# A change to a kernel

A Trainium2 kernel in raw Bass. Each change is traced through the code before it is run; then its result is given, and at the end why.

## The inputs

From the reference program:

~~~python
kernel_name = 'mk_recurrent_d2_jaxref_r8_6fe09d'
~~~

The reference program's inputs, by name, type and shape:

~~~text
L0_attn_x: float32 [2, 512, 256]
L0_attn_norm_scale: float32 [256]
L0_attn_in_proj_w: float32 [256, 1284]
L0_attn_conv_weight: float32 [4, 512]
L0_attn_conv_bias: float32 [512]
L0_attn_A_log: float32 [4]
L0_attn_dt_bias: float32 [4]
L0_attn_D: float32 [512]
L0_attn_out_proj_w: float32 [512, 256]
L0_ffn_gate_w: float32 [8, 256]
L0_ffn_fc1_w: float32 [8, 704, 256]
L0_ffn_fc2_w: float32 [8, 704, 256]
L0_ffn_proj_w: float32 [8, 256, 704]
L1_attn_Wq: float32 [2048, 256]
L1_attn_Wk: float32 [512, 256]
L1_attn_Wv: float32 [512, 256]
L1_attn_Wo: float32 [256, 2048]
L1_ffn_gamma: float32 [256]
L1_ffn_beta: float32 [256]
L1_ffn_weight: float32 [256, 256]
L1_ffn_bias: float32 [256]
L1_ffn_alpha: float32 [256]
~~~

## The kernel

This version passes the check below. Parts that the changes do not touch are left out, as marked.

~~~python
import concourse.bass as bass
from concourse import mybir
from contextlib import ExitStack
F32 = mybir.dt.float32
F32R = mybir.dt.float32r
BF16 = mybir.dt.bfloat16
U32 = mybir.dt.uint32
I32 = mybir.dt.int32
P = 128
BATCH, SEQ, C = 2, 512, 256
T = BATCH * SEQ
NT = T // P
TB = SEQ // P
KC = C // P
HALF = SEQ
DI, NH = 512, 4
NCH = DI // P
PROJ = 2 * DI + NH + 2 * P
DT0 = 2 * DI
B0, C0 = DT0 + NH, DT0 + NH + P
TAPS = 4
E, I = 8, 704
FULL = I // P
TAIL = I - FULL * P
NTAIL = E * TAIL // P
WM = 3 * C
FC2, PJ = C, 2 * C
H, KVH, HD = 32, 8, 64
GQ = H // KVH
GW = GQ * HD + 2 * HD
NR = GQ + 1
PAIRS = BATCH * GQ // 2
NCOL = P * TB * (TB + 1) // 2
PARAMS = {}
_at = 0
for _n, _k in (("norm_scale", KC), ("conv_w", NCH * TAPS), ("conv_b", NCH), ("D", NCH), ("dt_bias", NH),
               ("A_log", NH), ("gamma", KC), ("beta", KC), ("bias", KC), ("alpha", KC), ("gate_w", KC * E)):
    PARAMS[_n] = (_at, _k)
    _at += _k
NPARAM = _at
NCONST = 3 * P + E
NCOMB = E + NTAIL
NJ = 2 * T // P + E - 1
SLOTS = NJ * P
HC = FULL + 1
MASKED = -1e30
PROJS = [("ssm", m) for m in range(NCH)] + [("B", 0), ("C", 0)] + [("gate", m) for m in range(NCH)]
POFF = [P * j * (j + 1) // 2 for j in range(TB)]
SCORES = [[(0, 3, 0)], [(0, 2, 0), (0, 0, 3 * P)], [(0, 1, 0), (1, 1, 2 * P)], [(1, 3, 0)], [(1, 2, 0), (1, 0, 3 * P)]]
MASKS = [(3 * P, 3 * P), (2 * P, 2 * P), (P, 0), (3 * P, 3 * P), (2 * P, 2 * P)]
HEADS_AT = (3, 5)
TURNED = [[(0, 0, 0)], [(0, 1, 0), (0, 3, 3 * P)], [(1, 0, 0)], [(1, 1, 0), (1, 3, 3 * P)], [(0, 2, 0), (1, 2, 2 * P)]]
STEPS = 5 * PAIRS
LAG = 6
TO_V = 2
def schedule(kind):
    own = [(14, 0, "VO", 0, 0), (1, 8, "Kh", 1, 0), (2, 6, "Kl", 1, 0)]
    for r in range(PAIRS):
        for k in range(5):
            n = 5 * r + k
            own += [(n, 2, "S", r, k), (n, 4, "E", r, k), (n + LAG, 3, "T", r, k), (n + LAG + TO_V, 5, "A", r, k)]
        for h in range(2):
            own += [(5 * r + HEADS_AT[h], 5, "N", r, h)]
        own += [(5 * r + 4 + LAG + TO_V + 1, 1, "O", r, 0)]
    for b in range(BATCH):
        own += [(10 * b + 2, 8, "Vh", b, 0), (10 * b + 3, 8, "Vl", b, 0)]
        for m in range(KC):
            own += [(10 * b + 9 + LAG + TO_V + 3 + m, 8.5, "W", b * KC + m, 0)]
    def half(i, n, slow):
        z = [(n, 8, "Q", i, 0), (n + 1, 8, "Q", i, 1), (n + 1, 8, "r", i, 0), (n + 2, 8, "r", i, 1), (n + 3, 6, "a", i, 0),
             (n + 4, 6, "a", i, 1), (n + 5, 8, "h", i, 0)]
        return z + [(n + 6, 6, "l", i, 0), (n + 6 + slow, 6, "l", i, 1)]
    ready = [(11, 8, "Kh", 2, 0), (12, 6, "Kl", 2, 0)]
    if kind == "first":
        ready += [(0, 7, "KW", 0, 0), (3, 0, "VQ", 0, 0)] + half(1, 0, 1) + half(2, 7, 0) + half(3, 13, 0)
        for b in range(BATCH):
            n = 3 + 7 * b
            for k in range(2):
                ready += [(n + k, 8.2, "Kq", b, k), (n + k + 1, 8.2, "Kr", b, k), (n + k + 4, 6.2, "Ka", b, k)]
        ready += [(2, 8.4, "F", 0, 0), (5, 8.4, "F", 1, 0)]
        for k in range(KC * BATCH):
            ready += [(16 + k // 2, 8.4, "G", k, 0)]
    else:
        ready += [(0, 1, "VQ", 0, 0)] + half(2, 3, 0) + half(3, 13, 0)
    ends = [(4 + 2 * n, 8.6, "Z", n, 0) for n in range(KC * BATCH)]
    lists = {"first": [(own, False), (ready, False)], "middle": [(own, True), (own, False), (ready, False)],
             "last": [(own, True), (own, False)], "tail": [(own, True), (ends, False)]}[kind]
    picked = [(n - late * STEPS, p, late, op, i, k) for at, late in lists for n, p, op, i, k in at if (n >= STEPS) == late]
    return [z[2:] for z in sorted(picked, key=lambda z: z[:2])]
Q_MOVES = 4 * 16 * GQ
K_MOVES = 4 * 16
def layered_kernel(nc, x, params, consts, select, rope, w_in, w_out, w_moe, w_moe_tail, w_qkv, w_o, w_sign, out):
    ALU = mybir.AluOpType
    ACT = mybir.ActivationFunctionType
    AX = mybir.AxisListType
    ctx = ExitStack()
    with ctx:
        def sem(name):
            return ctx.enter_context(nc.semaphore(name))
        def sb(name, shape, dt=F32, scope=ctx):
            return scope.enter_context(nc.sbuf_tensor(name, shape, dt))
        bank = [ctx.enter_context(nc.psum_tensor(f"bank{i}", [P, HALF], F32)) for i in range(8)]
        cst = sb("cst", [P, NCONST])
        ident, upto, after = cst[:, 0:P], cst[:, P:2 * P], cst[:, 2 * P:3 * P]
        expert_no = cst[:, 3 * P:3 * P + E]
        ones = sb("ones", [P, P])
        par = sb("par", [P, NPARAM])
        x_tok = sb("x_tok", [P, NT, C])
        xnT = sb("xnT", [P, KC, T])
        xnT_hi = sb("xnT_hi", [P, KC, T], F32R)
        xnT_lo = sb("xnT_lo", [P, KC, T], F32R)
        sT = sb("sT", [P, KC, T])
        stats = sb("stats", [P, NT, 6])
        mv = sb("mv", [P, NT, 2])
        sv = sb("sv", [P, 10, NT])
# ... lines 116 to 123 left out
        def col(name, i=0):
            return par[:, PARAMS[name][0] + i:PARAMS[name][0] + i + 1]
        def cols(name):
            return par[:, PARAMS[name][0]:PARAMS[name][0] + PARAMS[name][1]]
# ... lines 128 to 165 left out
        BT = sb("BT", [P, T], F32, s1)
        CT = sb("CT", [P, T], F32, s1)
# ... lines 168 to 213 left out
        g1T = xnT
        wq_raw = sb("wq_raw", [P, KC, GQ * HD], F32, s3)
        wq_hi = sb("wq_hi", [P, KC, GQ * HD], F32R, s3)
        wq_lo = sb("wq_lo", [P, KC, GQ * HD], F32R, s3)
        wo_raw = sb("wo_raw", [P, 2, C], F32, s3)
        wo_hi = sb("wo_hi", [P, 2, C], F32R, s3)
# ... lines 220 to 223 left out
        q_mix = kv_raw[:, :, :, :]
        q_hi = sb("q_hi", [P, 2, HALF], F32R, s3)
        q_lo = sb("q_lo", [P, 2, HALF], F32R, s3)
        qT = sb("qT", [P, BATCH, GQ, HALF], F32R, s3)
        k_exp = sb("k_exp", [P, HALF], F32, s3)
        kT = sb("kT", [P, BATCH, 2, HALF], F32R, s3)
# ... lines 230 to 240 left out
        def k_mix(r, b):
            if r == 0:
                return prob[:, b, :, :].rearrange("p h n -> p (h n)")[:, 0:4 * HALF].rearrange("p (i j n) -> p i j n", i=2, j=2)
            return v_all[:, b * TB:(b + 1) * TB, :].rearrange("p (i j) n -> p i j n", i=2)
        s3.close()
        x_sorted = nc.dram_tensor("x_sorted", (SLOTS, C), F32, kind="Internal").ap()
        slot_row = nc.dram_tensor("slot_row", (SLOTS, 1), U32, kind="Internal").ap()
        y_rows = nc.dram_tensor("y_rows", (2 * T + SLOTS, C), F32, kind="Internal").ap()
        k_rows = nc.dram_tensor("k_rows", (KVH, HD // 2, 2, T), F32, kind="Internal").ap()
        v_rows = nc.dram_tensor("v_rows", (T, KVH * HD), F32, kind="Internal").ap()
        def sems(names):
            return (sem(n) for n in names.split())
# ... lines 253 to 283 left out
        v_full, v_copied, kx_full, kx_roped, kadd_done, k_in, khi_done, klo_done, vhi_done, vlo_done = sems(
            "v_full v_copied kx_full kx_roped kadd_done k_in khi_done klo_done vhi_done vlo_done")
        qadd_done, qhi_done, qlo_done = sems("qadd_done qhi_done qlo_done")
        x_full = [sem(f"x{k}_full") for k in range(2)]
        x_roped = [sem(f"x{k}_roped") for k in range(2)]
        w_added = [sem(f"w{k}_added") for k in range(KC)]
        q_in = [sem(f"q_in{b}") for b in range(BATCH)]
        v_in = [sem(f"v_in{b}") for b in range(BATCH)]
        v_out = [sem(f"v_out{b}") for b in range(BATCH)]
        k_out = [sem(f"k_out{i}") for i in range(3)]
        score_full, max_ready, exp_done, rinv_ready, prob_ready, pt_full, phi_done, plo_done, av_done = sems(
            "score_full max_ready exp_done rinv_ready prob_ready pt_full phi_done plo_done av_done")
        ohi_done, olo_done, wo_full = sems("ohi_done olo_done wo_full")
        ends = {}
        def end_phase(eng):
            k = ends[eng.engine] = ends.get(eng.engine, 0) + 1
            eng.drain().then_inc(phase_done, 1)
            eng.wait_ge(phase_done, 5 * k)
        def stepper(eng, signal):
            n = [0]
            def then(ins):
                n[0] += 1
                ins.then_inc(signal, 1)
                eng.wait_ge(signal, n[0])
            return then
        vec = nc.vector
        TT, TS, STT = vec.tensor_tensor, vec.tensor_scalar, vec.scalar_tensor_tensor
# ... lines 311 to 313 left out
        def carried(c):
            return c - c // TB
        @block.sync
        def _(sp):
# ... lines 318 to 324 left out
            def load_wk(r, c, s, to):
                at = GQ * HD + s * HD // 2
                sp.dma_start(to.rearrange("p (g d) -> p g d", g=GQ),
                             w_qkv[r * GQ:(r + 1) * GQ, :, c, at:at + HD // 2].rearrange("g p d -> p g d")).then_inc(kv_in, 16)
            for i in range(2):
                for c in range(KC):
                    if i == 1:
                        sp.dma_start(kv_raw[:, i, c, :].rearrange("p (g d) -> p g d", d=HD),
                                     w_qkv[:, :, c, (GQ + i) * HD:(GQ + i + 1) * HD].rearrange("g p d -> p g d")).then_inc(kv_in, 16)
                    for s in range(2 * (1 - i)):
                        load_wk(0, c, s, kv_raw[:, 0, c, s * P:(s + 1) * P])
# ... lines 336 to 341 left out
            sp.wait_ge(owner_ready, 1)
            end_phase(sp)
            tails = w_moe_tail.rearrange("j p (b h q) -> j h p b q", h=2, q=TAIL)
            tail_rows = w_moe_tail.rearrange("j (h q) n -> j h q n", h=2)
            wv = w_moe.rearrange("(e i) p n -> e i p n", i=FULL)
            xr = x_sorted.rearrange("(j p) c -> p j c", p=P)
            def expert(j):
                s = j % 3
                e = sp.value_load(owner[0:1, j:j + 1], min_val=0, max_val=E - 1)
                if j > 2:
                    sp.wait_ge(row_full, j - 2)
                sp.dma_start(wm[:, s, :, :], wv[bass.ds(e, 1), :, :, :].rearrange("a i p n -> p (a i) n")).then_inc(expert_in[s], 16)
                for f in range(2):
                    sp.dma_start(wtl[:, s, :, f * TAIL:(f + 1) * TAIL],
                                 tails[bass.ds(e // 2, 1), bass.ds(e % 2, 1), :, 2 * f:2 * f + 2, :].rearrange(
                                     "a b p k q -> (a b p) k q")).then_inc(expert_in[s], 16)
                sp.dma_start(ptl[TAIL:P, s, :], tail_rows[bass.ds(e // 2, 1), bass.ds(e % 2, 1), :, PJ:WM].rearrange(
                    "a b q n -> (a b q) n")).then_inc(expert_in[s], 16)
            sp.wait_ge(sent, 4 * NT * 16)
            sp.wait_ge(pad_zero, 2)
            sp.dma_start(xg[:, 0:1, :], xr[:, 0:1, :]).then_inc(xg_in[0], 16)
            expert(0)
            sp.dma_start(xg[:, 1:4, :], xr[:, 1:4, :]).then_inc(xg_in[1], 16)
            expert(1)
            sp.dma_start(xg[:, 4:NJ, :], xr[:, 4:NJ, :]).then_inc(xg_in[2], 16)
            with nc.allow_non_contiguous_dma(reason="one index per row"):
                sp.dma_start(to_row[:, :], slot_row.rearrange("(j p) a -> p (j a)", p=P)).then_inc(to_row_in, 16)
            expert(2)
            sp.dma_start(wsg, w_sign).then_inc(l1_in, 16)
            sp.dma_start(rp, rope).then_inc(l1_in, 16)
            for j in range(3, NJ):
                expert(j)
            sp.wait_ge(wsign_ready, KC)
            sp.wait_ge(turns_full, 1)
            sp.wait_ge(wsT_full, 1)
            yv = y_rows[0:2 * T, :].rearrange("(k t p) c -> p k t c", k=2, p=P)
            for u in range(2):
                sp.wait_ge(row_out[u], (NJ + 1 - u) // 2 * 16)
            for n in range(NT // 2):
                for k in range(2):
                    sp.dma_start(gy[:, k, 2 * n:2 * n + 2, :], yv[:, k, 2 * n:2 * n + 2, :]).then_inc(pair_in[n], 16)
            end_phase(sp)
            def move_q(g, b):
                hh = g * 2 + b
                for src, done in ((q_hi, qhi_done), (q_lo, qlo_done)):
                    at = 0 if src is q_hi else 2
                    sp.wait_ge(done, hh + 1 if at == 0 else hh * 2 + 2)
                    if at == 0 and g > 0:
                        sp.wait_ge(score_full, g * STEPS + (b * 10 + 10 - STEPS))
                    for i in range(2):
                        for h in range(GQ):
                            sp.dma_start(qT[(at + i) * 32:(at + i + 1) * 32, b, h, :].bitcast(F32),
                                         src[h * 32:(h + 1) * 32, i, :].bitcast(F32)).then_inc(q_in[b], 16)
            def store_k(r, b):
                to = k_rows.rearrange("(r g) d i t -> r (g d) i t", r=2)[r, :, :, b * HALF:(b + 1) * HALF]
                sp.wait_ge(kadd_done, 4 * r + 2 * b + 2)
                sp.dma_start(to, k_mix(r, b)[:, :, 0, :]).then_inc(k_out[2 if r else b], 16)
            def spread_k(g, b):
                hh = g * 2 + b
                if hh > 0:
                    sp.wait_ge(klo_done, hh)
                for p in range(4):
                    src = k_rows[g, :, p % 2, b * HALF:(b + 1) * HALF] if g else k_mix(0, b)[0:32, p % 2, 0, :]
                    sp.dma_start(k_exp[p * 32:(p + 1) * 32, :], src).then_inc(k_in, 16)
            def load_v(g, b):
                if g > 0:
                    sp.wait_ge(vlo_done, g * 2 + (b - 1))
                src = v_rows.rearrange("(t p) (g d) -> g p t d", p=P, d=HD)
                sp.dma_start(v_exp[:, b * TB:(b + 1) * TB, :], src[g, :, b * TB:(b + 1) * TB, :]).then_inc(v_in[b], 16)
            def load_wq(g):
                if g > 0:
                    sp.wait_ge(wqlo_done, g)
                for c in range(KC):
                    src = w_qkv[g, :, c, 0:GQ * HD]
                    for s in range(2):
                        sp.dma_start(wq_raw[:, c, s * P:(s + 1) * P].rearrange("p (h d) -> p h d", h=GQ),
                                     src.rearrange("p (h s d) -> p s h d", s=2, d=HD // 2)[:, s, :, :]).then_inc(wq_in, 16)
            def load_wo(g):
                if g > 0:
                    sp.wait_ge(wolo_done, g)
                sp.dma_start(wo_raw[:, :, :], w_o[g, :, :, :]).then_inc(wo_in, 16)
            load_wq(0)
            load_wo(0)
            for c in range(KC):
                for s in range(2):
                    load_wk(1, c, s, wk_raw[:, c, s * P:(s + 1) * P])
            sp.wait_ge(kadd_done, 2)
            spread_k(0, 0)
            move_q(0, 0)
            store_k(0, 0)
            store_k(0, 1)
            spread_k(0, 1)
            load_wq(1)
            for b in range(BATCH):
                sp.wait_ge(v_copied, (b + 1) * TB)
                sp.dma_start(v_rows.rearrange("(t p) n -> p t n", p=P)[:, b * TB:(b + 1) * TB, :],
                             v_all[:, b * TB:(b + 1) * TB, :]).then_inc(v_out[b], 16)
# ... lines 439 to 453 left out
            def group(g, more):
                move_q(g, 1)
                spread_k(g + 1, 0)
                load_v(g + 1, 0)
                if more:
                    load_wq(g + 2)
                move_q(g + 1, 0)
                spread_k(g + 1, 1)
                load_v(g + 1, 1)
                load_wo(g + 1)
# ... lines 464 to 473 left out
        def _(dve):
            then = stepper(dve, vstep)
            def norm_stats(src, ready=None):
                for t in range(NT):
                    if ready:
                        ready(t)
                    ins = vec.bn_stats(stats[:, t, :], src[:, t, :])
                    ins.then_inc(stat_ready, 1)
                dve.wait_ge(stat_ready, NT * norms[0] + NT)
                for t in range(NT):
                    ins = vec.bn_aggr(mv[:, t, :], stats[:, t, :])
                    ins.then_inc(aggr_ready, 1)
                dve.wait_ge(aggr_ready, NT * norms[0] + NT)
                norms[0] += 1
            norms = [0]
            roots = [0]
            def rsqrt_asked(src, eps):
                TS(root_arg, src, eps, None, ALU.add).then_inc(var_ready, 1)
            def rsqrt_made(dst):
                roots[0] += 1
                dve.wait_ge(root_ready, roots[0])
                then(vec.reciprocal(dst, root))
                then(TT(sv[:, 3, :], root_arg, dst, ALU.mult))
                then(TT(sv[:, 3, :], sv[:, 3, :], dst, ALU.mult))
                then(TS(sv[:, 3, :], sv[:, 3, :], -0.5, 1.5, ALU.mult, ALU.add))
                then(TT(dst, dst, sv[:, 3, :], ALU.mult))
            def rsqrt(dst, src, eps):
                rsqrt_asked(src, eps)
                rsqrt_made(dst)
            root_arg, root = sv[:, 0, :], sv[:, 2, :]
# ... lines 504 to 512 left out
            then(TT(sv[:, 7, :], rstd, rrms, ALU.mult))
            for src, scale, ready in ((h_tok, sv[:, 7, :], h_ready), (xn_tok, rstd, xn_ready)):
                for t in range(NT):
                    TS(src[:, t, :], x_tok[:, t, :], mv[:, t, 0:1], scale[:, t:t + 1], ALU.subtract, ALU.mult).then_inc(ready, 1)
            for k in range(KC * BATCH):
                b, c = k // KC, k % KC
# ... lines 519 to 588 left out
            def weigh_experts():
                dve.wait_ge(e2_ready, 1)
                then(TS(pr[:, 2, :], pr[:, 1, :], 1.0, None, ALU.add))
                then(vec.reciprocal(pr[:, 3, :], pr[:, 2, :]))
                TT(pr[:, 4, :], pr[:, 1, :], pr[:, 3, :], ALU.mult).then_inc(pr_ready, 1)
# ... lines 594 to 608 left out
            def lower_y(c):
                ts = slice(c * P, (c + 1) * P)
                dve.wait_ge(y_hi_done, c + 1)
                TT(y_lo[:, c % 3, :, :], gate[:, :, ts], y_hi[:, c % 3, :, :].bitcast(F32), ALU.subtract).then_inc(y_lo_done, 1)
            def residual(n):
                dve.wait_ge(s_full, n + 1)
                TT(s_tok[:, 2 * n:2 * n + 2, :], bank[6 + n % 2][:, :].rearrange("p (t c) -> p t c", c=C),
                   xn_tok[:, 2 * n:2 * n + 2, :], ALU.add).then_inc(s_part, 1)
# ... lines 617 to 630 left out
            def scan_back(c):
# ... lines 632 to 637 left out
                if c % TB:
                    TT(state[:, :, :], state[:, :, :], added, ALU.add).then_inc(state_ready, 1)
                else:
                    vec.tensor_copy(state[:, :, :], added).then_inc(state_ready, 1)
                dve.wait_ge(dx_ready, c + 1)
                then(TT(dx[:, c % 2, :, :], yv, dx[:, c % 2, :, :], ALU.add))
                TT(gate[:, :, ts], dx[:, c % 2, :, :], gate[:, :, ts], ALU.mult).then_inc(y_ready, 1)
            for c in range(NT + 1):
# ... lines 646 to 651 left out
                if c == 1:
                    weigh_experts()
                if c > 5 and c % 2 == 0:
                    residual(c // 2 - 3)
            lower_y(NT - 1)
# ... lines 657 to 662 left out
            def rows(j):
                dve.wait_ge(row_full, j + 1)
                if j > 1:
                    dve.wait_ge(row_out[j % 2], j // 2 * 16)
                vec.tensor_copy(y_row[:, j % 2, :], bank[6][:, 0:C]).then_inc(row_taken, 1)
            def centre_signs():
                dve.wait_ge(l1_in, 32)
                for i, (s, at) in enumerate(((0, 0), (1, 0), (1, HD // 2))):
                    vec.tensor_copy(rp4[:, i, :, :, :], rp[:, :, s, at:at + HD // 2].unsqueeze(2).to_broadcast(
                        [P, TB, 4, HD // 2])).then_inc(rp4_ready, 1)
                then(vec.reduce_sum(wst[:, :, 0:1], wsg, axis=AX.X))
                then(TS(wst[:, :, 1:2], wst[:, :, 0:1], 1.0 / C, None, ALU.mult))
                for m in range(KC):
                    TS(wcen[:, m, :], wsg[:, m, :], wst[:, m, 1:2], None, ALU.subtract).then_inc(wcen_ready, 1)
                TT(ab[:, :], cols("alpha"), cols("bias"), ALU.mult).then_inc(ab_ready, 1)
# ... lines 678 to 693 left out
            def mixed_pair(n):
                dve.wait_ge(pair_in[n], 32)
                for t in (2 * n, 2 * n + 1):
                    then(TS(gy[:, 0, t, :], gy[:, 0, t, :], pr[:, 3, t:t + 1], None, ALU.mult))
                    STT(out=gate_y[:, t, :], in0=gy[:, 1, t, :], scalar=pr[:, 4, t:t + 1], in1=gy[:, 0, t, :], op0=ALU.mult,
                        op1=ALU.add).then_inc(mixed, 1)
            def add_pair(n):
                dve.wait_ge(sg_done, n + 1)
                xt2 = x_tok[:, 2 * n:2 * n + 2, :]
                TT(xt2, xt2, gate_y[:, 2 * n:2 * n + 2, :], ALU.add).then_inc(x_ready, 1)
# ... lines 704 to 715 left out
            def lower_norm(k):
                b, c = k // KC, k % KC
                cs = slice(b * HALF, (b + 1) * HALF)
                dve.wait_ge(hi_done, KC * BATCH + k + 1)
                TT(xnT_lo[:, c, cs], bank[k][:, :], xnT_hi[:, c, cs].bitcast(F32), ALU.subtract).then_inc(lo_done, 1)
            def rope_part(mix, x, k):
                TT(mix[:, 0, k, :], x, turns[:, k, :], ALU.mult)
                return TT(mix[:, 1, 1 - k, :], x, turns[:, 2 * (1 - k), :], ALU.mult)
            def rope_k(r, b, k, bk):
                dve.wait_ge(kx_full, 4 * r + 2 * b + k + 1)
                rope_part(k_mix(r, b), bk[:, :], k).then_inc(kx_roped, 1)
            def rope_q(hh, k):
                dve.wait_ge(x_full[k], hh + 1)
                if not (isinstance(hh, int) and hh == 0):
                    dve.wait_ge(qlo_done, hh * 2)
                rope_part(q_mix, bank[6 + k][:, :], k).then_inc(x_roped[k], 1)
            def attend(now, steps):
                for late, op, i, k in steps:
                    g = now - 1 if late else now
                    q = g * PAIRS + i
                    u = q * 5 + k
                    if op == "S":
                        bk = bank[(i + k) % 2]
                        dve.wait_ge(score_full, u + 1)
                        segs = SCORES[k]
                        if k == 2:
                            vec.tensor_reduce(out=nmax[:, i % 2, :, 1:2], in_=bk[:, :].rearrange("p (h n) -> p h n", h=2),
                                              op=ALU.max, axis=AX.X, negate=True).then_inc(max_ready, 1)
                        else:
                            for h, j, at in segs:
                                ins = vec.tensor_reduce(out=nmax[:, i % 2, h, j:j + 1], in_=bk[:, at:at + (j + 1) * P],
                                                        op=ALU.max, axis=AX.X, negate=True)
                            ins.then_inc(max_ready, 1)
# ... lines 749 to 770 left out
                    elif op == "Kr":
                        if k == 0:
                            dve.wait_ge(v_out[i], 16)
                        rope_k(1, i, k, bank[6 + k])
                    elif op == "F" and i == 0:
                        dve.wait_ge(tr_full, 3 * KC * BATCH)
                        norm_stats(xn1)
# ... lines 778 to 792 left out
            lower_norm(2)
            dve.wait_ge(qhi_done, 1)
            TT(q_lo[:, :, :], q_mix[:, :, 0, :], q_hi[:, :, :].bitcast(F32), ALU.subtract).then_inc(qlo_done, 2)
            lower_norm(3)
            for k in range(2):
# ... lines 798 to 816 left out
        def _(act):
            actv = nc.scalar.activation
            def root(n):
                act.wait_ge(var_ready, n + 1)
                actv(sv[:, 2, :], sv[:, 0, :], ACT.Sqrt).then_inc(root_ready, 1)
# ... lines 822 to 827 left out
            for k in range(2 * KC * BATCH):
# ... lines 829 to 831 left out
                if k < KC * BATCH:
                    actv(hT[:, c, cs], bank[k][:, :], ACT.Copy, scale=col("norm_scale", c))
                    actv(hT_hi[:, c, cs], bank[k][:, :], ACT.Copy, scale=col("norm_scale", c)).then_inc(hi_done, 1)
                else:
                    actv(xnT[:, c, cs], bank[k][:, :], ACT.Copy).then_inc(xnT_ready, 1)
            actv(a_neg[:, :], cols("A_log"), ACT.Exp).then_inc(dt_given, 1)
# ... lines 838 to 844 left out
            for b in range(BATCH):
                cs = slice(b * HALF, (b + 1) * HALF)
                for kind, m in PROJS:
# ... lines 848 to 855 left out
                    elif kind == "C":
                        actv(CT[:, cs], bk[:, :], ACT.Copy).then_inc(pr_taken, 1)
                    else:
                        actv(gate[:, m, cs], bk[:, :], ACT.Silu).then_inc(pr_taken, 1)
                    n += 1
# ... lines 861 to 863 left out
            def upper_y(c):
                ts = slice(c * P, (c + 1) * P)
                act.wait_ge(y_ready, c + 1)
                if c > 2:
                    act.wait_ge(s_full, (c - 3) // 2 + 1)
                actv(y_hi[:, c % 3, :, :], gate[:, :, ts], ACT.Copy).then_inc(y_hi_done, 1)
# ... lines 870 to 892 left out
            def turned_x(j):
                act.wait_ge(xg_full, j + 1)
                if j > 1:
                    act.wait_ge(hid_full, 3 * j - 3)
                actv(xgT[:, j % 2, :, :], bank[7][:, 0:KC * P].rearrange("p (k n) -> p k n", k=KC), ACT.Copy).then_inc(xgT_ready, 1)
# ... lines 898 to 903 left out
            actv(kv_hi[:, 1, :, :], kv_raw[:, 1, :, :], ACT.Copy)
            act.wait_ge(k_scaled, 1)
            actv(kv_hi[:, 0, :, 0:2 * P], kv_raw[:, 0, :, 0:2 * P], ACT.Copy).then_inc(w_hi_done, 1)
            turned_x(0)
            turned_x(1)
            for j in range(NJ):
                u = j % 2
                if j == 8:
                    for m in range(KC):
                        act.wait_ge(wcen_ready, m + 1)
                        actv(wsg[:, m, :], wcen[:, m, :], ACT.Sign).then_inc(wsign_ready, 1)
                act.wait_ge(hid_full, 3 * j + 1)
                if j > 1:
                    act.wait_ge(hE_done, 2 * j - 2)
                actv(sil[:, u, 0:4 * P], bank[3 * u][:, :], ACT.Silu).then_inc(sil_done, 1)
                act.wait_ge(hid_full, 3 * j + 3)
                actv(sil[:, u, 4 * P:5 * P], bank[3 * u + 2][:, 0:P], ACT.Silu)
                actv(sil[TAIL:P, u, 5 * P:6 * P], bank[3 * u + 2][0:TAIL, 2 * P:3 * P], ACT.Silu).then_inc(sil_done, 1)
                if j + 2 < NJ:
                    turned_x(j + 2)
            act.wait_ge(turns_full, 1)
            for i in range(3):
                ins = actv(turns[:, i, :], bank[i][:, :], ACT.Copy)
            ins.then_inc(turns_ready, 1)
            act.wait_ge(wsT_full, 1)
            actv(wsT[:, :, :], bank[4][:, :].rearrange("p (k o) -> p k o", k=KC), ACT.Copy).then_inc(wsT_ready, 1)
            for n in range(NT // 2):
                act.wait_ge(mixed, 2 * n + 2)
                actv(gate_y[:, 2 * n:2 * n + 2, :], gate_y[:, 2 * n:2 * n + 2, :], ACT.Silu).then_inc(gated, 1)
            end_phase(act)
            def split_wq(g):
                act.wait_ge(wq_in, g * 64 + 64)
                if not (isinstance(g, int) and g == 0):
                    act.wait_ge(x_full[1], g * 2)
                actv(wq_hi[:, :, :], wq_raw[:, :, :], ACT.Copy).then_inc(wqhi_done, 1)
            def copy_v(t):
                act.wait_ge(v_full, t + 1)
                actv(v_all[:, t, :], bank[t // TB * 2 + t % 2][:, :], ACT.Copy).then_inc(v_copied, 1)
            def upper_q(now, i):
                hh = now * 2 + i
                act.wait_ge(qadd_done, hh * 2 + 2)
                if i > 0:
                    act.wait_ge(q_in[(i - 1) % 2], now * Q_MOVES + (i + 1) // 2 * Q_MOVES)
                actv(q_hi[:, :, :], q_mix[:, :, 0, :], ACT.Copy).then_inc(qhi_done, 1)
            def upper_k(now, i):
                hh = now * 2 + i
                act.wait_ge(k_in, hh * K_MOVES + K_MOVES)
                if not (isinstance(now, int) and now * STEPS + i * 10 - 10 <= 0):
                    act.wait_ge(score_full, now * STEPS + (i * 10 - 10))
                actv(kT[:, i % 2, 0, :], k_exp[:, :], ACT.Copy).then_inc(khi_done, 1)
            def attend(now, steps):
                for late, op, i, k in steps:
                    g = now - 1 if late else now
                    q = g * PAIRS + i
                    u = q * 5 + k
                    if op == "E":
                        bk = bank[(i + k) % 2]
                        act.wait_ge(max_ready, u + 1)
                        if k == 0 and (not isinstance(g, int) or q > 1):
                            act.wait_ge(pt_full, q * 5 - 5)
                        if k == 0 and isinstance(g, int) and q < 2:
                            act.wait_ge(k_out[q], 16)
                        for h, j, at in SCORES[k]:
                            ins = actv(prob[:, i % 2, h, POFF[j]:POFF[j] + (j + 1) * P], bk[:, at:at + (j + 1) * P], ACT.Exp,
                                       bias=nmax[:, i % 2, h, j:j + 1], accum_out=rsum[:, i % 2, h, j:j + 1])
                        ins.then_inc(exp_done, 1)
                    elif op == "T":
                        b_ = (i + k) % 4
                        act.wait_ge(pt_full, u + 1)
                        act.wait_ge(av_done, u + 1)
                        actv(p_hi[:, b_, :], bank[2 + b_ % 2][:, :], ACT.Copy).then_inc(phi_done, 1)
                    elif op == "O":
                        b, m = i // 2, i % 2
                        act.wait_ge(av_done, q * 5 + 9)
                        if m == 0 and not (isinstance(g, int) and b * KC + g * (BATCH * KC) <= 1):
                            act.wait_ge(wo_full, g * (BATCH * KC) + (b * KC - 1))
                        actv(o_hi[:, b, m, :], bank[4 + m][:, :], ACT.Copy).then_inc(ohi_done, 1)
                    elif op == "VO":
                        act.wait_ge(wo_in, g * 16 + 16)
                        act.wait_ge(wo_full, g * (BATCH * KC) + 1)
                        actv(wo_hi[:, :, :], wo_raw[:, :, :], ACT.Copy).then_inc(wohi_done, 1)
                    elif op == "VQ":
                        split_wq(now + 1)
                    elif op == "KW":
                        act.wait_ge(kv_in, 160)
                        actv(wk_raw[:, :, :], wk_raw[:, :, :], ACT.Copy, scale=HD ** -0.5).then_inc(k_scaled, 1)
                        act.wait_ge(k_scaled, 2)
                        actv(wk_hi[:, :, :], wk_raw[:, :, :], ACT.Copy).then_inc(w_hi_done, 1)
                    elif op == "h":
                        upper_q(now, i)
                    elif op == "Kh":
                        upper_k(now, i)
                    elif op == "Vh":
                        ts = slice(i * TB, (i + 1) * TB)
                        act.wait_ge(v_in[i], now * 16 + 16)
                        if not (isinstance(now, int) and now == 0):
                            act.wait_ge(av_done, now * STEPS + (10 * i - 6))
                        actv(v_hi[:, ts, HD:2 * HD], v_exp[:, ts, :], ACT.Copy).then_inc(vhi_done, 1)
                    elif op == "F" and i == 0:
                        root(3)
                    elif op == "G":
                        b, c = i // KC, i % KC
                        act.wait_ge(tr_full, 3 * KC * BATCH + i + 1)
                        actv(signT[:, c, b * HALF:(b + 1) * HALF], bank[6 + i % 2][:, :], ACT.Sign, scale=col("gamma", c),
                             bias=col("beta", c)).then_inc(sign_ready, 1)
                    elif op == "Z":
                        m, s = i // 2, i % 2
                        act.wait_ge(sign_full, i + 1)
                        actv(g1T[:, m, s * HALF:(s + 1) * HALF], bank[i % 2][:, :], ACT.Silu,
                             scale=col("alpha", m), bias=ab[:, m:m + 1]).then_inc(g1_ready, 1)
            root(2)
            split_wq(0)
            for k in range(KC * BATCH):
                b, c = k // KC, k % KC
                act.wait_ge(tr_full, 2 * KC * BATCH + k + 1)
                actv(xnT_hi[:, c, b * HALF:(b + 1) * HALF], bank[k][:, :], ACT.Copy).then_inc(hi_done, 1)
            copy_v(0)
            copy_v(1)
            upper_q(0, 0)
            copy_v(2)
            upper_k(0, 0)
            for t in range(3, NT):
                copy_v(t)
            act.sem_inc(exp_done, 2)
            act.wait_ge(ab_ready, 1)
            attend(0, schedule("first"))
            with act.Fori(0, KVH // 2 - 1) as gp:
                for a in range(2):
                    attend(gp * 2 + (1 + a), schedule("middle"))
            attend(KVH - 1, schedule("last"))
            attend(KVH, schedule("tail"))
        @block.gpsimd
        def _(gp_):
            GT = pool.tensor_tensor
            pool.memset(zeros[:, :], 0.0).then_inc(pool_ready, 1)
            pool.iota(tile_no[:, :], [[1, NJ]], base=0, channel_multiplier=0).then_inc(pool_ready, 1)
            pool.iota(row_to[:, :, :], [[T, 2], [P, NT]], base=0, channel_multiplier=1).then_inc(pool_ready, 1)
            pool.iota(spare_to[:, :], [[P, NJ]], base=2 * T, channel_multiplier=1).then_inc(pool_ready, 1)
            gp_.wait_ge(w_hi_done, 1)
            GT(w_in_lo[:, :, :], w_in_sb[:, :, :], w_in_hi[:, :, :].bitcast(F32), ALU.subtract).then_inc(w_lo_done, 1)
            gp_.wait_ge(w_hi_done, 2)
            GT(w_out_lo[:, :, :], w_out_sb[:, :, :], w_out_hi[:, :, :].bitcast(F32), ALU.subtract).then_inc(w_lo_done, 1)
            def first_tap(b):
                for m in range(NCH):
                    gp_.wait_ge(ssm_in, b * NCH + m + 1)
                    pool.tensor_scalar(xs[:, m, b * HALF:(b + 1) * HALF], ssm[:, m, TAPS - 1:TAPS - 1 + SEQ],
                                       col("conv_w", m * TAPS + TAPS - 1), col("conv_b", m), ALU.mult, ALU.add).then_inc(conv_start, 1)
            for b in range(BATCH):
                first_tap(b)
            gp_.wait_ge(dt_ready, 1)
            def decay(c):
                if c > 1:
                    gp_.wait_ge(decay_full, c - 1)
                GT(decay_in[:, c % 2, :, :], upto.unsqueeze(1).to_broadcast([P, NH, P]),
                   dts[:, 7, c, :].unsqueeze(2).to_broadcast([P, NH, P]), ALU.mult).then_inc(decay_ready, 1)
            def send(t):
                for k in range(2):
                    to = bass.IndirectOffsetOnAxis(ap=slot_u[:, 2 * t + k:2 * t + k + 1], axis=0)
                    pool.indirect_dma_start(out=x_sorted, out_offset=to, in_=xn_tok[:, t, :], in_offset=None).then_inc(sent, 16)
                    pool.indirect_dma_start(out=slot_row, out_offset=to, in_=row_to[:, k, t:t + 1], in_offset=None).then_inc(sent, 16)
            decay(0)
            for c in range(NT):
                ts = slice(c * P, (c + 1) * P)
                if c + 1 < NT:
                    decay(c + 1)
                if c == 0:
# ... lines 1070 to 1102 left out
            def split_wq(g):
                gp_.wait_ge(wqhi_done, g + 1)
                GT(wq_lo[:, :, :], wq_raw[:, :, :], wq_hi[:, :, :].bitcast(F32), ALU.subtract).then_inc(wqlo_done, 1)
            def lower_k(hh, b):
                gp_.wait_ge(khi_done, hh + 1)
                GT(kT[:, b, 1, :], k_exp[:, :], kT[:, b, 0, :].bitcast(F32), ALU.subtract).then_inc(klo_done, 1)
            def add_k(r, b, k):
                mix = k_mix(r, b)
                gp_.wait_ge(kx_roped, 4 * r + 2 * b + 2)
                GT(mix[:, k, 0, :], mix[:, k, 0, :], mix[:, k, 1, :], ALU.add).then_inc(kadd_done, 1)
            def attend(now, steps):
                for late, op, i, k in steps:
                    g = now - 1 if late else now
                    q = g * PAIRS + i
                    hh = now * 2 + i
                    if op == "N":
                        gp_.wait_ge(rinv_ready, q * 2 + (k + 1))
# ... lines 1120 to 1128 left out
                    elif op == "a":
                        gp_.wait_ge(x_roped[1], hh + 1)
                        GT(q_mix[:, k, 0, :], q_mix[:, k, 0, :], q_mix[:, k, 1, :], ALU.add).then_inc(qadd_done, 1)
                    elif op == "l":
                        gp_.wait_ge(qhi_done, hh + 1)
                        GT(q_lo[:, k, :], q_mix[:, k, 0, :], q_hi[:, k, :].bitcast(F32), ALU.subtract).then_inc(qlo_done, 1)
                    elif op == "Kl":
                        lower_k(hh, i % 2)
                    elif op == "KW":
                        gp_.wait_ge(w_hi_done, 4)
# ... lines 1139 to 1154 left out
        def _(pe):
            def tr(dst, src):
                return nc.tensor.transpose(dst, src, ident)
            def split3(dst, w_h, w_l, m_h, m_l, start, stop):
                mm(dst, w_l, m_h, start=start, stop=False)
                mm(dst, w_h, m_l, start=False, stop=False)
                return mm(dst, w_h, m_h, start=False, stop=stop)
            pe.wait_ge(cst_in, 16)
            for k in range(2 * KC * BATCH):
                b, c = k // KC % BATCH, k % KC
                src, ready = (h_tok, h_ready) if k < KC * BATCH else (xn_tok, xn_ready)
                pe.wait_ge(ready, (b + 1) * TB)
                for t in range(TB):
                    ins = tr(bank[k][:, t * P:(t + 1) * P], src[:, b * TB + t, c * P:(c + 1) * P])
                ins.then_inc(tr_full, 1)
            pe.wait_ge(hi_done, KC * BATCH)
# ... lines 1171 to 1182 left out
            for b in range(BATCH):
                cs = slice(b * HALF, (b + 1) * HALF)
                for kind, m in PROJS:
                    at = {"gate": m * P, "ssm": DI + m * P, "B": B0, "C": C0}[kind]
                    bk = bank[2 + n % 6]
                    if n >= 6:
# ... lines 1189 to 1193 left out
                    for c in range(KC):
                        ins = split3(bk[:, :], w_in_hi[:, c, at:at + P], w_in_lo[:, c, at:at + P],
                                     hT_hi[:, c, cs], hT_lo[:, c, cs], c == 0, c == KC - 1)
                    ins.then_inc(pr_full, 1)
# ... lines 1198 to 1205 left out
            def out_rows(t):
                if t == 0:
                    pe.wait_ge(w_lo_done, 2)
                if t > 3 and t % 2 == 0:
                    pe.wait_ge(s_part, t // 2 - 1)
                pe.wait_ge(y_lo_done, t + 1)
                for k in range(NCH):
                    ins = split3(bank[6 + t // 2 % 2][:, t % 2 * C:(t % 2 + 1) * C], y_hi[:, t % 3, k, :], y_lo[:, t % 3, k, :],
                                 w_out_hi[:, k, :], w_out_lo[:, k, :], k == 0, k == NCH - 1)
                if t % 2:
                    ins.then_inc(s_full, 1)
# ... lines 1217 to 1225 left out
            def scan_front(c):
                ts = slice(c * P, (c + 1) * P)
                pe.wait_ge(decay_ready, c + 1)
                if c:
                    pe.wait_ge(exps_ready, c)
                else:
                    pe.wait_ge(route_taken, 1)
                    pe.wait_ge(rank_taken, 1)
# ... lines 1234 to 1272 left out
            def turn_x(j):
                pe.wait_ge(xg_in[min((j + 3) // 4, 2)] if j < 4 else xg_in[2], 16)
                if j > 0:
                    pe.wait_ge(xgT_ready, j)
                for c in range(KC):
                    ins = tr(bank[7][:, c * P:(c + 1) * P], xg[:, j, c * P:(c + 1) * P])
                ins.then_inc(xg_full, 1)
# ... lines 1280 to 1286 left out
                def part(dst, w):
                    for c in range(KC):
                        ins = mm(dst, w(c), xgT[:, u, c, :], start=c == 0, stop=c == KC - 1)
                    return ins
# ... lines 1291 to 1299 left out
            def project(j):
                s, u = j % 3, j % 2
                pe.wait_ge(hE_done, 2 * j + 2)
                if j > 0:
                    pe.wait_ge(row_taken, j)
                for i in range(HC):
                    ins = mm(bank[6][:, 0:C], hE[:, u, i * P:(i + 1) * P], wm[:, s, i, PJ:WM] if i < FULL else ptl[:, s, :],
                             start=i == 0, stop=i == HC - 1)
                ins.then_inc(row_full, 1)
# ... lines 1309 to 1330 left out
            def turn_norm(k, ready, bk):
                b, c = k // KC, k % KC
                pe.wait_ge(ready, (NT if ready is h_ready else NT) + (b + 1) * TB)
                for t in range(TB):
                    ins = tr(bk[:, t * P:(t + 1) * P], xn1[:, b * TB + t, c * P:(c + 1) * P])
                ins.then_inc(tr_full, 1)
            def on_rows(dst, w_h, w_l, b):
                cs = slice(b * HALF, (b + 1) * HALF)
                for c in range(KC):
                    ins = split3(dst, w_h(c), w_l(c), xnT_hi[:, c, cs], xnT_lo[:, c, cs], c == 0, c == KC - 1)
                return ins
            def make_q(hh, b, k):
                on_rows(bank[6 + k][:, :], lambda c: wq_hi[:, c, k * P:(k + 1) * P], lambda c: wq_lo[:, c, k * P:(k + 1) * P], b).then_inc(x_full[k], 1)
            def make_k(r, b, k, bk):
                w_h, w_l = (wk_hi, wk_lo) if r else (kv_hi[:, 0, :, :], kv_lo[:, 0, :, :])
                on_rows(bk[:, :], lambda c: w_h[:, c, k * P:(k + 1) * P], lambda c: w_l[:, c, k * P:(k + 1) * P], b).then_inc(kx_full, 1)
            def make_v(t):
                if t % TB > 1:
                    pe.wait_ge(v_copied, t - 1)
                ts = slice(t * P, (t + 1) * P)
                for c in range(KC):
                    ins = split3(bank[t // TB * 2 + t % 2][:, :], xnT_hi[:, c, ts], xnT_lo[:, c, ts], kv_hi[:, 1, c, :], kv_lo[:, 1, c, :],
                                 c == 0, c == KC - 1)
                ins.then_inc(v_full, 1)
            def attend(now, steps, held):
                for late, op, i, k in steps:
                    g = now - 1 if late else now
                    q = g * PAIRS + i
                    u = q * 5 + k
                    b = i // 2
                    if op in ("Q", "Kq", "G", "W"):
                        z = i % 2 if op in ("G", "W") else k
                        pe.wait_ge(held[z][0], held[z][1])
                    if op == "S":
                        if k == 0 and i % 2 == 0:
                            pe.wait_ge(q_in[b], now * Q_MOVES + Q_MOVES)
                            pe.wait_ge(klo_done, now * 2 + (b + 1))
                        pe.wait_ge(exp_done, u + 1)
                        for h, j, at in SCORES[k]:
                            n = (j + 1) * P
                            dst = bank[(i + k) % 2][:, at:at + n]
                            qs = qT[:, b, 2 * (i % 2) + h, j * P:(j + 1) * P]
                            mm(dst, qs, kT[:, b, 0, 0:n], start=(h, j, at) == SCORES[k][0], stop=False)
                            mm(dst, qs, kT[:, b, 1, 0:n], start=False, stop=False)
                        lo, moved = MASKS[k]
                        mm(bank[(i + k) % 2][:, lo:HALF], mask_b[:, :], id_b[:, moved:moved + HALF - lo], start=False,
                           stop=True).then_inc(score_full, 1)
                    elif op == "T":
                        if k in (0, 2):
                            pe.wait_ge(prob_ready, q * 2 + (1 if k == 0 else 2))
                        pe.wait_ge(plo_done, u + 1)
                        for h, j, at in TURNED[k]:
                            for r in range(j, TB):
                                ins = tr(bank[2 + (i + k) % 2][:, at + (r - j) * P:at + (r - j + 1) * P],
                                         prob[:, i % 2, h, POFF[r] + j * P:POFF[r] + (j + 1) * P])
                        ins.then_inc(pt_full, 1)
                    elif op == "A":
# ... lines 1388 to 1392 left out
                        b_ = (i + k) % 4
                        for h, j, at in TURNED[k]:
                            n = (TB - j) * P
                            dst = bank[4 + i % 2][:, j * P:j * P + n]
                            vs = slice(HD, 3 * HD) if h == 0 else slice(0, 2 * HD)
                            last = k == 4 and h == 1
                            ins = split3(dst, v_hi[:, b * TB + j, vs], v_lo[:, b * TB + j, vs], p_hi[:, b_, at:at + n],
                                         p_lo[:, b_, at:at + n], k == 0, last)
                        ins.then_inc(av_done, 1)
                    elif op == "W":
# ... lines 1403 to 1411 left out
                    elif op == "Q":
                        hh = now * 2 + i
                        if k == 0 and i % 2 == 0:
                            pe.wait_ge(wqlo_done, now + (i // 2 + 1))
                        make_q(hh, i % 2, k)
                        held[k] = (x_roped[k], hh + 1)
                    elif op == "Kq":
                        pe.wait_ge(w_lo_done, 4)
# ... lines 1420 to 1461 left out
            attend(KVH - 1, schedule("last"), [(x_roped[k], KVH * 2) for k in range(2)])
            pe.wait_ge(exp_done, KVH * STEPS + 2)
            pe.wait_ge(wsT_ready, 1)
            attend(KVH, schedule("tail"), [(w_added[m], (KVH - 1) * BATCH) for m in range(KC)])
# ... lines 1466 to 1476 left out
    after = p[:, None] > p[None, :]
# ... lines 1478 to 1491 left out
def kernel(**inputs):
# ... lines 1493 to 1496 left out
    def by_column(v):
        return v.reshape(-1, P).T
    def rows(v):
        return np.broadcast_to(v, (P, v.shape[0]))
# ... lines 1501 to 1510 left out
    def chunks(f, n):
        return f.reshape(n, P, KC, P).transpose(0, 3, 2, 1).reshape(n, P, C)
    cut = FULL * P
    w_moe = np.concatenate([chunks(f[:, :cut], E * FULL) for f in fc] + [pj[:, :cut].reshape(E * FULL, P, C)], 2)
    w_tail = np.concatenate([chunks(f[:, cut:], NTAIL) for f in fc] + [pj[:, cut:].reshape(NTAIL, P, C)], 2)
    wq = a["L1_attn_Wq"].reshape(KVH, GQ * HD, KC, P)
    wk, wv = (a[f"L1_attn_{n}"].reshape(KVH, HD, KC, P) for n in ("Wk", "Wv"))
    w_qkv = np.concatenate([wq, wk, wv], 1).transpose(0, 3, 2, 1)
# ... lines 1519 to 1528 left out
    args = [nc.dram_tensor(k, v.shape, mybir.dt.from_np(v.dtype), kind="ExternalInput").ap() for k, v in sent.items()]
    args.append(nc.dram_tensor("out_x", (T, C), F32, kind="ExternalOutput").ap())
# ... lines 1531 to 1534 left out
~~~

## The check

Each version is built for the chip and then run in the instruction-level simulator with its race detector on. The run must end, and the outputs must be finite and agree with the reference within bounds. A version can fail by a data race, a semaphore race, a deadlock, NaN or inf, wrong values, a read of memory that it has not written, or a refusal by the build. The simulator fills memory that was never written with NaN and refuses most reads of bytes that still belong to an earlier tile. The race detector takes semaphore waits and drains, with what follows from them, as order. Queue order serves between TensorE's matmuls and transposes, except in the row-tile case below; on another engine it does not order a compute instruction's write after an earlier compute instruction's read, whatever the distance. It also counts as data races, when nothing orders them, two engines on one PSUM bank and 32-partition quadrant, reads included; two matmuls from different row tiles of one tiling mode into one bank and quadrant; and two Pool instructions in which different Q7 cores both read or both write the same 16 partitions, the cores being counted from each operand's start partition. A wait on an engine's compute instruction covers its earlier compute instructions. Most reads of SBUF or PSUM bytes last written under another tensor's name are refused, padding included.

## Change 1, to the kernel above

~~~diff
--- before.py
+++ after.py
@@ -68,7 +68,7 @@
             own += [(10 * b + 9 + LAG + TO_V + 3 + m, 8.5, "W", b * KC + m, 0)]
     def half(i, n, slow):
         z = [(n, 8, "Q", i, 0), (n + 1, 8, "Q", i, 1), (n + 1, 8, "r", i, 0), (n + 2, 8, "r", i, 1), (n + 3, 6, "a", i, 0),
-             (n + 4, 6, "a", i, 1), (n + 5, 8, "h", i, 0)]
+             (n + 4, 6, "a", i, 1), (n + 5, 8, "h", i, 0), (n + 8, 8.9, "m", i, 0)]
         return z + [(n + 6, 6, "l", i, 0), (n + 6 + slow, 6, "l", i, 1)]
     ready = [(11, 8, "Kh", 2, 0), (12, 6, "Kl", 2, 0)]
     if kind == "first":
@@ -383,15 +383,13 @@
             end_phase(sp)
             def move_q(g, b):
                 hh = g * 2 + b
-                for src, done in ((q_hi, qhi_done), (q_lo, qlo_done)):
-                    at = 0 if src is q_hi else 2
-                    sp.wait_ge(done, hh + 1 if at == 0 else hh * 2 + 2)
-                    if at == 0 and g > 0:
-                        sp.wait_ge(score_full, g * STEPS + (b * 10 + 10 - STEPS))
-                    for i in range(2):
-                        for h in range(GQ):
-                            sp.dma_start(qT[(at + i) * 32:(at + i + 1) * 32, b, h, :].bitcast(F32),
-                                         src[h * 32:(h + 1) * 32, i, :].bitcast(F32)).then_inc(q_in[b], 16)
+                sp.wait_ge(qhi_done, hh + 1)
+                if g > 0:
+                    sp.wait_ge(score_full, g * STEPS + (b * 10 + 10 - STEPS))
+                for i in range(2):
+                    for h in range(GQ):
+                        sp.dma_start(qT[i * 32:(i + 1) * 32, b, h, :].bitcast(F32),
+                                     q_hi[h * 32:(h + 1) * 32, i, :].bitcast(F32)).then_inc(q_in[b], 16)
             def store_k(r, b):
                 to = k_rows.rearrange("(r g) d i t -> r (g d) i t", r=2)[r, :, :, b * HALF:(b + 1) * HALF]
                 sp.wait_ge(kadd_done, 4 * r + 2 * b + 2)
@@ -945,6 +943,15 @@
                 if i > 0:
                     act.wait_ge(q_in[(i - 1) % 2], now * Q_MOVES + (i + 1) // 2 * Q_MOVES)
                 actv(q_hi[:, :, :], q_mix[:, :, 0, :], ACT.Copy).then_inc(qhi_done, 1)
+            def move_lower_q(now, i):
+                hh = now * 2 + i
+                act.wait_ge(qlo_done, hh * 2 + 2)
+                if i > 1 or not isinstance(now, int):
+                    act.wait_ge(score_full, now * STEPS + (i * 10 + 10 - STEPS))
+                for s in range(2):
+                    for h in range(GQ):
+                        act.dma_start(qT[(2 + s) * 32:(3 + s) * 32, i % 2, h, :].bitcast(F32),
+                                      q_lo[h * 32:(h + 1) * 32, s, :].bitcast(F32)).then_inc(q_in[i % 2], 16)
             def upper_k(now, i):
                 hh = now * 2 + i
                 act.wait_ge(k_in, hh * K_MOVES + K_MOVES)
@@ -991,6 +998,8 @@
                         actv(wk_hi[:, :, :], wk_raw[:, :, :], ACT.Copy).then_inc(w_hi_done, 1)
                     elif op == "h":
                         upper_q(now, i)
+                    elif op == "m":
+                        move_lower_q(now, i)
                     elif op == "Kh":
                         upper_k(now, i)
                     elif op == "Vh":
@@ -1022,6 +1031,7 @@
             upper_q(0, 0)
             copy_v(2)
             upper_k(0, 0)
+            move_lower_q(0, 0)
             for t in range(3, NT):
                 copy_v(t)
             act.sem_inc(exp_done, 2)
~~~

### Trace

1. The hunks in order.
 - `schedule.half`: adds `(n + 8, 8.9, "m", i, 0)` to each half.
 - `move_q` on SP: the `q_lo` half is removed. What stays is the `q_hi` wait, the `score_full` wait, and 8 DMAs into `qT` partitions 0 to 63, incrementing `q_in[b]`.
 - ACT `move_lower_q(now, i)`: new. It waits on `qlo_done` and `score_full`, then issues 8 DMAs from `q_lo` into `qT` partitions 64 to 127, incrementing `q_in[i % 2]`.
 - ACT `attend`: new branch `"m"`.
 - ACT preamble: `move_lower_q(0, 0)` after `upper_k(0, 0)`.

2. Count per half. `Q_MOVES = 4*16*GQ = 256`, that is 16 DMAs of 16. SP now supplies 2*4*16 = 128 and ACT must supply 128. Every wait on `q_in` asks for a multiple of 256: PE `now * Q_MOVES + Q_MOVES`, and ACT `now * Q_MOVES + (i + 1) // 2 * Q_MOVES`. So every half needs its ACT part.

3. Removed waits. SP loses `wait_ge(qlo_done, hh * 2 + 2)`. The new ACT code carries the same value. For `g > 0` the old `score_full` wait sat before both parts. ACT repeats it as `now * STEPS + (i * 10 + 10 - STEPS)`. With now=0, i=2 this is 10; SP's `g * STEPS + (b * 10 + 10 - STEPS)` with g=1, b=0 is also 10. They agree, so rows 64 to 127 of batch 0 are overwritten only after the ten scores of group 0, batch 0. For i=1, now=0 the destination is unused so far, so no wait is needed.

4. Preamble call. Does `move_lower_q(0, 0)` find its data? DVE does `TT(q_lo...)...then_inc(qlo_done, 2)` after `wait_ge(qhi_done, 1)` and `lower_norm(2)`. ACT issued all `hi_done` increments and `upper_q(0, 0)` earlier. The wait for 2 is met by that instruction. The DVE lines just before it are partly left out, but the printed ones need nothing from `copy_v(3)` onward. SP's `move_q(0, 0)` adds 128, so `q_in[0]` reaches 256. `upper_q(0, 1)` waits for exactly 256.

5. Operands. A DMA issued from ACT is HWDGE, copying float32 to float32 views, SBUF to SBUF, with no cast or accumulate. The Trainium skill's "DMA: Bandwidth & Descriptors" ties casts and accumulation to GpSimd. Each source is 32 partitions by 512 elements, and dim 0 carries the partitions. Legal.

6. The schedule by hand. `PAIRS = 2*4//2 = 4`, `STEPS = 20`. For "first":
 - `half(1, 0, 1)`: h at 5, l at 6 and 7, m at 8.
 - `half(2, 7, 0)`: h at 12, l at 13 and 13, m at 15.
 - `half(3, 13, 0)`: h at 18, l at 19 and 19, m at 21.
 For "middle":
 - `half(2, 3, 0)`: h at 8, l at 9, m at 11.
 - `half(3, 13, 0)`: h at 18, l at 19, m at 21.
 Does the entry at 21 survive? The pick is `if (n >= STEPS) == late`. The lists are `"first": [(own, False), (ready, False)]` and `"middle": [(own, True), (own, False), (ready, False)]`. `ready` appears only with late False. At n=21 the test is `True == False`, so the entry is dropped. "last" and "tail" do not contain `ready` at all. Before the change the largest n in a half was 19, so nothing was lost.

7. Consequence for `q_in[1]`. Increments to it on ACT come only from "m" with odd i, i=1 or i=3. i=1 occurs once, in "first", at step 8. i=3 is never emitted.
 - Group 0, batch 1: SP `move_q(0, 1)` 128 plus ACT i=1 128, total 256.
 - Group 1, batch 1: SP `move_q(1, 1)` 128, ACT 0, total 384.

8. First waits during "first".
 - `upper_q(0, 2)` at step 12 waits `q_in[1] >= 0 + 3//2*256 = 256`. Its m (i=1) stood at step 8, earlier on ACT, and its `qlo_done` wait for 4 is met by the two Pool `l` entries at 6 and 7. Met.
 - `upper_q(0, 3)` at step 18 waits `q_in[0] >= 0 + 4//2*256 = 512`. m for i=2 is at 15, ahead of it, and SP's `move_q(1, 0)` gives the other 128. Met.
 - PE "S" for batch 1 in group 0 waits `q_in[1] >= 256`. Met.
 So the first group finishes normally.

9. First trip of the Fori, `now` = 1. The ACT order reaches "h", i=2 at step 8: `act.wait_ge(q_in[(i - 1) % 2], now * Q_MOVES + (i + 1) // 2 * Q_MOVES)` is `q_in[1] >= 256 + 256 = 512`. The value can be at most 384. Could another increment fill the gap? The next SP increment of `q_in[1]` is `move_q(2, 1)`, waiting for `qhi_done >= 2*2+1+1 = 6`. `qhi_done` is raised only by `upper_q`: one in the preamble and three in "first" make 4. The fifth is the instruction being held, and the sixth comes after it. ACT can issue no further "m" either, since it is stopped. The gap is never filled.

10. The peers. PE's "S" at step 10 of the same group, i=2, k=0, waits `q_in[1] >= 1*256+256 = 512` and would stop for the same reason. DVE, Pool and SP then run out of work that depends on ACT's exps and `qhi_done`. Everything halts.

11. Does another fault come earlier? `q_lo` reuse: Pool "l" waits for `qhi_done`, and `upper_q` waits for the full 256 of the previous half, including the ACT DMAs that read `q_lo`. This orders the overwrite. Mixed increments from two queues on `q_in`: the skill's DMA page warns that two in-flight transfers on one semaphore can fill an intermediate count. Here SP's next part for batch 0 waits for `score_full >= 10` and ACT's m waits for the same, both behind PE's wait at 256. For batch 1, SP's `move_q(1, 1)` waits for `qhi_done >= 4` and `score_full >= 20`, behind both waits at 256. No wait takes a foreign increment before the stop.

12. Weighing. The lost "m" for i=3 is certain on every schedule, because it is decided when the lists are built. The other new accesses are ordered. The forecast is that group 0 passes and ACT then stops for ever on `q_in[1] >= 512` at 384: a deadlock.

Verdict before the run: it deadlocks (chance of passing: 2 in 100).

### Result

The version deadlocked.

~~~text
DeadlockException: Deadlock detected!
simulate(): machine quiescent with 9 timeline(s) still parked — deadlock:
  Core 0: SP waits for ACT, ACT waits for SP.
  The program has branches, so an instruction said to be still to come may never run.
  Core 0: SP is stuck at I-1172 (EventSemaphore, just before kernel.py:391): qhi_done (Sem226) is 4 and must be >= 5. ACT I-3834 (Activation, kernel.py:945) would add 1, but ACT is stuck at it; 3 more instructions would add to it.
  Core 0: ACT is stuck at I-3834 (Activation, kernel.py:945): q_in1 (Sem235) is 384 and must be >= 512. SP I-1192 (DMACopy, kernel.py:391) would add 16, but comes 16 instructions after I-1172, where SP is stuck; 47 more instructions would add to it.
  Core 0: PE is stuck at I-7318 (EventSemaphore, just before kernel.py:1383): q_in1 (Sem235) is 384 and must be >= 512. SP I-1192 (DMACopy, kernel.py:391) would add 16, but comes 16 instructions after I-1172, where SP is stuck; 47 more instructions would add to it.
  Core 0: DVE is stuck at I-2512 (TensorTensor, kernel.py:753): phi_done (Sem249) is 23 and must be >= 24. ACT I-3693 (Activation, kernel.py:981) adds 1 on each pass of its loop, and ACT is stuck in that loop at I-3834; 65 more instructions would add to it.
  Core 0: PL is stuck at I-4883 (TensorTensor, kernel.py:11
~~~

## Trying a fix

Steps 6, 7 and 9 found this: `half(3, 13, 0)` puts "m" at 21, which the pick drops, so `q_in1` holds 384 against 512 and SP's `qhi_done` stays 4. The PL line is cut. The entry must stand below `STEPS`, after both "l" entries: `n + 6 + slow`.

~~~diff
--- before.py
+++ after.py
@@ -69,5 +69,5 @@
     def half(i, n, slow):
         z = [(n, 8, "Q", i, 0), (n + 1, 8, "Q", i, 1), (n + 1, 8, "r", i, 0), (n + 2, 8, "r", i, 1), (n + 3, 6, "a", i, 0),
-             (n + 4, 6, "a", i, 1), (n + 5, 8, "h", i, 0), (n + 8, 8.9, "m", i, 0)]
+             (n + 4, 6, "a", i, 1), (n + 5, 8, "h", i, 0), (n + 6 + slow, 8.9, "m", i, 0)]
         return z + [(n + 6, 6, "l", i, 0), (n + 6 + slow, 6, "l", i, 1)]
     ready = [(11, 8, "Kh", 2, 0), (12, 6, "Kl", 2, 0)]
~~~

The "m" entries now stand at 7, 13 and 19 in "first" and at 9 and 19 in "middle", so every half supplies 256. The risk is ACT waiting too early. At steps 9 and 19 the preceding "E" already needs scores 10 and 20 of the group, and Pool's "l" entries depend only on the earlier "h". Later increments of `q_in` follow the waits. Left-out Pool and DVE lines, and faults hidden in later groups, remain the doubt. Chance of passing: 88 in 100.

The patched version passed the check.

The run confirms that the patch cures the fault; the patched version was not run on a chip. ACT still moves `q_lo`, so no part of the change is given up. "must stand below `STEPS`, after both "l" entries" is too strong. A late list could also carry "m", with `now - 1` in its counts, and the `qlo_done` wait orders the move after both "l" entries wherever "m" stands. On ACT, "m" has to follow its own "h", because "l" waits for `qhi_done`, and it has to precede the next half's "h", which waits for the increments of "m". "depend only on the earlier "h"" is false: Pool first passes entries such as "N", which waits for `rinv_ready`.

## Why change 1 failed

The deciding rule is the kernel's own filter in `picked`: an entry past the period exists only if its list also appears with late True. Before the change, SP's `move_q` moved both `q_hi` and `q_lo`, outside that filter.

A chip would be harmed: the Trainium skill's "Debugging Trainium Hangs" names an unsatisfiable set of waits as a cause of hangs. This was not run on a chip.

The trace in hindsight. The forecast of a deadlock was right. Steps 6, 7 and 9 decided it, and they hold.

Step 8 is false in "So the first group finishes normally". Group 0's "W" entries for batch 1 sit at 10 + 9 + 6 + 2 + 3 + m = 30 and 31, that is late steps 10 and 11, and PE stops before them at "S" of step 10, whose priority 2 precedes 8.5. Step 12 repeats this in "group 0 passes".

The stop in the loop settles the doubt about `move_lower_q(0, 0)` in the preamble, whose neighbouring DVE lines are partly left out: group 0's scores ran. The patched version passed with that call unchanged.

To carry over. When an entry is added to a software-pipelined step list, compute its step for the latest offset and check that some list with the matching `late` flag keeps it. Then recount the semaphore it feeds over one full group.
